# A change to a kernel

A Trainium2 kernel in raw Bass. Each change is traced through the code before it is run; then its result is given, and at the end why.

## The inputs

From the reference program:

~~~python
kernel_name = 'mk_gps_d1_gnn_r8_7035f7'
~~~

The reference program's inputs, by name, type and shape:

~~~text
x: float32 [6250, 256]
src: int32 [100000]
dst: int32 [100000]
edge_type_8: int32 [100000]
L0_gnn_bases: float32 [2, 30, 256, 256]
L0_gnn_coeffs: float32 [2, 8, 30]
L0_gnn_self_loops: float32 [2, 256, 256]
L0_mix_wq: float32 [256, 256]
L0_mix_bq: float32 [256]
L0_mix_wk: float32 [256, 256]
L0_mix_bk: float32 [256]
L0_mix_wv: float32 [256, 256]
L0_mix_bv: float32 [256]
L0_mix_wo: float32 [256, 256]
L0_mix_bo: float32 [256]
L0_ffn_router_w: float32 [32, 256]
L0_ffn_router_b: float32 [32]
L0_ffn_W1: float32 [32, 256, 64]
L0_ffn_b1: float32 [32, 64]
L0_ffn_W2: float32 [32, 64, 256]
L0_ffn_b2: float32 [32, 256]
~~~

## The kernel

This version passes the check below. Parts that the changes do not touch are left out, as marked.

~~~python
from contextlib import ExitStack
import numpy as np
import concourse.bass as bass
from concourse import mybir
F32 = mybir.dt.float32
F32R = mybir.dt.float32r
BF16 = mybir.dt.bfloat16
I32 = mybir.dt.int32
ALU = mybir.AluOpType
ACT = mybir.ActivationFunctionType
AX = mybir.AxisListType
ds = bass.ds
P = 128
N, D = 6250, 256
NB = -(-N // P)
NP = NB * P
LAST = N - (NB - 1) * P
# ... lines 18 to 20 left out
R = 8
NBASE = 30
TPG = 4
NG = -(-NT // TPG)
NTP = NG * TPG
RG = 16
FREE = 2
HALF = 2
# ... lines 29 to 41 stand in the diff
SEEN = {}
def reach(eng, sem, n=1):
    SEEN[sem.name] = SEEN.get(sem.name, 0) + n
    eng.wait_ge(sem, SEEN[sem.name])
class Scope:
    def __init__(self, nc, ctx, tag):
        self.nc, self.ctx, self.tag = nc, ctx, tag
    def sb(self, name, shape, dt=F32):
        return self.ctx.enter_context(self.nc.sbuf_tensor(f"{self.tag}_{name}", shape, dt))
    def ps(self, name, shape, dt=F32):
        return self.ctx.enter_context(self.nc.psum_tensor(f"{self.tag}_{name}", shape, dt))
    def sem(self, name):
        return self.nc.alloc_semaphore(f"{self.tag}_{name}")
class Shared:
    def __init__(self, nc, ctx):
        s = Scope(nc, ctx, "g")
        self.xT = s.sb("xT", [P, H2, NP])
        self.dst = s.sb("dst", [P, NTP])
        self.idx = s.sb("idx", [P, NTP], I32)
        self.bound = s.sb("bound", [1, P], I32)
        self.reuse = s.sb("reuse", [1, NG - RG], I32)
        self.iota = s.sb("iota", [P, P])
        self.ident = s.sb("ident", [P, P])
        self.zero = s.sb("zero", [P, P], BF16)
        self.blockno = s.sb("blockno", [P, NB + 1])
        self.dinv = s.sb("dinv", [P, NB])
        self.nodei = s.sb("nodei", [P, NB], I32)
        self.one = s.sb("one", [P, P], BF16)
# ... lines 70 to 75 stand in the diff
        self.table = [dram(f"table{l}", (NP * R, D), F32) for l in range(2)]
# ... lines 77 to 83 stand in the diff
    for q in range(4):
        at, p = (l * 4 + q) * R, q % 2 * (P // 2)
        eng.dma_start(wr[p + lo:p + hi, q // 2, :].rearrange("p (r o) -> p r o", r=R),
                      by_input(g.wrel[at:at + R, :])[lo:hi, :, :]).then_inc(sem, 16)
WEIGHTS_IN = 16 * 4
def table_rows(g, l, b):
    return g.table[l][ds(b * (P * R), P * R), :].rearrange("(p r) d -> p (r d)", r=R)
def startup(nc, g, a):
    G = 7
    NCH = NB // G
    PIECE = 2048
# ... lines 95 to 97 left out
    WB = 4
# ... lines 99 to 101 left out
    CH = [(lo, lo + 512) for lo in range(0, R * D, 512)]
    NC = len(CH)
    NPAIR = (NB + 1) // 2
    with ExitStack() as ctx:
        s = Scope(nc, ctx, "pre")
# ... lines 107 to 111 left out
        edge = xs[:, 0:2 * G, :].rearrange("p b d -> p (b d)").bitcast(I32)
        dsti, eti, srci, dl = (edge[:, k * NTP:(k + 1) * NTP] for k in range(4))
        before = s.sb("before", [P, NG - 1])
        b128i = s.sb("b128i", [P, 1], I32)
        b128 = s.sb("b128", [P, 1])
        bf = s.sb("bf", [P, 1])
        bi = s.sb("bi", [P, 1], I32)
        iti = s.sb("iti", [P, P], I32)
        bni = s.sb("bni", [P, NB + 1], I32)
        uio = s.sb("uio", [1, NG - RG], I32)
        ush = s.sb("ush", [1, NG - RG], I32)
        idi = s.sb("idi", [P, P], I32)
# ... lines 124 to 126 left out
        rows = s.sb("rows", [P, 2, R * D])
# ... lines 128 to 133 left out
        x_in = [s.sem(f"x_in{c}") for c in range(NCH)]
        x_pad, io, const_ok, e_in = (s.sem(n) for n in ("x_pad", "io", "const_ok", "e_in"))
        var_ok, std_ok, xn_ok, xT_ps, xT_ok = (s.sem(n) for n in ("var_ok", "std_ok", "xn_ok", "xT_ps", "xT_ok"))
        bi_ok, bi_out, bound_in = (s.sem(n) for n in ("bi_ok", "bi_out", "bound_in"))
        cf_in, w_ps, w_sb = (s.sem(n) for n in ("cf_in", "w_ps", "w_sb"))
        wr_in = [s.sem(f"wr_in{k}") for k in range(len(PARTS))]
        bs_in = [s.sem(f"bs_in{k}") for k in range(BUF)]
        w_out = [s.sem(f"w_out{k}") for k in range(WB)]
        whigh_ok, wlow_ok, high_ok, low_ok, chunk_ok, chunk_free = (s.sem(n) for n in (
            "whigh_ok", "wlow_ok", "high_ok", "low_ok", "chunk_ok", "chunk_free"))
        stored = [s.sem(f"stored{k}") for k in range(2)]
        dve_own = g.dve_own
        bases = [a["L0_gnn_bases"][l].rearrange("b (q i) o -> q b (i o)", q=4) for l in range(2)]
        block = ctx.enter_context(nc.Block())
        def chunk_at(b):
            return 1 if b == 1 else (b + 10) // G if b > 1 and (b + 10) % G == 0 and (b + 10) // G < NCH else 0
        def stage(n):
            if n % WB < 2 or n >= NPC:
                return wst[:, n % 2, :]
            at = 4 * G + (n % WB - 2) * (PIECE // D)
            return xs[0:4 * R, at:at + PIECE // D, :].rearrange("p b d -> p (b d)")
        def piece_after(b):
            c, late = divmod(b - EVERY - 1, EVERY)
            return NPC + c if late == 0 and 0 <= c < NPC else None
        @block.sync
        def _(eng):
            def rows_in(c):
                full = G if c < NCH - 1 else G - 1
                eng.dma_start(xs[:, c * G:c * G + full, :],
                              a["x"][c * G * P:(c * G + full) * P, :].rearrange("(b p) d -> p b d", p=P)).then_inc(x_in[c], 16)
                if full < G:
                    eng.dma_start(xs[0:LAST, NB - 1, :], a["x"][(NB - 1) * P:N, :]).then_inc(x_in[c], 16)
            def load(n):
                l, c = divmod(n, NPC)
# ... lines 168 to 176 left out
            for j, (lo, hi) in enumerate(PARTS):
                for k in range(WB):
                    eng.wait_ge(w_out[k], 16 * ((hi + WB - 1 - k) // WB))
                load_weights(eng, g, rows, 0, wr_in[j], lo * PIECE // D, hi * PIECE // D)
# ... lines 181 to 189 left out
        @block.gpsimd
        def _(eng):
            eng.memset(xs[:, NB - 1, :], 0.0).then_inc(x_pad, 1)
            eng.iota(idi[:, :], [[-1, P]], base=0, channel_multiplier=1).then_inc(io, 1)
            eng.iota(iti[:, :], [[1, P]], base=0, channel_multiplier=0).then_inc(io, 1)
            eng.iota(bni[:, :], [[P, NB + 1]], base=0, channel_multiplier=0).then_inc(io, 1)
            eng.iota(b128i[:, :], [[1, 1]], base=0, channel_multiplier=P).then_inc(io, 1)
            eng.iota(uio[:, :], [[1, NG - RG]], base=2, channel_multiplier=0).then_inc(io, 1)
            eng.iota(g.nodei[:, :], [[P, NB]], base=0, channel_multiplier=1).then_inc(io, 1)
            eng.memset(g.one[:, :], -1.0).then_inc(io, 1)
            eng.wait_ge(io, 7)
            nc.gpsimd.affine_select(out=g.notri[:, :], in_=g.one[:, :], compare_op=ALU.is_ge, fill=0.0, base=0,
# ... lines 202 to 206 left out
            eng.dma_start(dl[:, :], a["dst"][P - 1:P, :].to_broadcast([P, NTP])).then_inc(e_in, 16)
# ... lines 208 to 213 left out
        def _(eng):
            V = nc.vector
            def seq(ins):
                ins.then_inc(dve_own, 1)
                reach(eng, dve_own)
            def stats(c):
                eng.wait_ge(x_in[c], 16 if c < NCH - 1 else 32)
# ... lines 221 to 233 left out
            def low_part(b):
# ... lines 235 to 237 left out
                V.tensor_tensor(low[:, b % 2, :, :], g.xT[:, :, b * P:(b + 1) * P], high[:, b % 2, :, :],
                                ALU.subtract).then_inc(low_ok, 1)
            def edges():
# ... lines 241 to 244 left out
                last = dl[:, TPG - 1:(NG - 1) * TPG:TPG]
# ... lines 246 to 252 left out
            V.tensor_scalar(g.ident[:, :], idi[:, :], 0.0, None, ALU.is_equal).then_inc(const_ok, 1)
# ... lines 254 to 261 left out
            for n, (lo, hi) in enumerate(CH):
                eng.wait_ge(whigh_ok, n + 1)
                V.tensor_tensor(wlow[:, :, lo:hi], rows[:, :, lo:hi], whigh[:, :, lo:hi], ALU.subtract).then_inc(wlow_ok, 1)
# ... lines 265 to 320 left out
        def _(eng):
# ... lines 322 to 329 left out
            def weights(n):
                l, c = divmod(n, NPC)
# ... lines 332 to 334 left out
                for q in range(4):
                    i = 4 * n + q
                    eng.wait_ge(w_ps, i + 1)
                    nc.scalar.copy(stage(n)[:, q * 512:(q + 1) * 512], psum[0:4 * R, 6 + i % 2, :]).then_inc(w_sb, 1)
                eng.wait_ge(w_sb, 4 * n + 4)
                eng.dma_start(g.wrel[l * 4 * R:(l + 1) * 4 * R, c * PIECE:(c + 1) * PIECE], stage(n)).then_inc(w_out[k], 16)
            def high_part(b):
                eng.wait_ge(xT_ok, b // 2 + 1)
                nc.scalar.copy(high[:, b % 2, :, :], g.xT[:, :, b * P:(b + 1) * P]).then_inc(high_ok, 1)
            def store(b):
                if b >= 2:
                    eng.wait_ge(stored[b % 2], 16 * (b // 2))
                for n, (lo, hi) in enumerate(CH):
                    eng.wait_ge(chunk_ok, NC * b + n + 1)
                    nc.scalar.copy(rows[:, b % 2, lo:hi], psum[:, n, 0:hi - lo]).then_inc(chunk_free, 1)
                eng.wait_ge(chunk_free, NC * (b + 1))
                eng.dma_start(table_rows(g, 0, b), rows[:, b % 2, :]).then_inc(stored[b % 2], 16)
# ... lines 352 to 359 left out
            for lo, hi in CH:
                nc.scalar.copy(whigh[:, :, lo:hi], rows[:, :, lo:hi]).then_inc(whigh_ok, 1)
            eng.wait_ge(wlow_ok, NC)
            for b in range(NB):
# ... lines 364 to 366 left out
                if piece_after(b) is not None:
# ... lines 368 to 376 left out
class Aggregate:
    def __init__(self, nc, s, g, l):
        self.nc, self.g, self.l = nc, g, l
        self.width = D + 1 if l == 0 else D
        self.ring = s.sb("ring", [P, RG, TPG, ROW])
        self.col = s.sb("col", [P, P])
        self.oh = s.sb("oh", [P, HALF, TPG // HALF, P])
        self.pagg = s.ps("pagg", [P, 2, 512])
        sems = g.agg_sems
        self.pairs = s.sem("pairs")
        self.groups_in, self.gate, self.ring_ok = sems["groups_in"], sems["gate"], sems["ring_ok"]
        self.landed = [s.sem(f"landed{j}") for j in range(RG)]
# ... lines 389 to 391 left out
    def groups_of(self, eng, b):
        return (eng.value_load(self.g.bound[0:1, ds(b, 1)], min_val=0, max_val=NG - 1),
                eng.value_load(self.g.bound[0:1, ds(b + 1, 1)], min_val=0, max_val=NG - 1))
    def count(self, eng, between=None):
        for q in range(NG):
            eng.wait_ge(self.landed[q % RG], 16 * sum(min(TPG, NT - p * TPG) for p in range(q % RG, q + 1, RG)))
            eng.sem_inc(self.groups_in, 1)
            if between:
                between(q)
    def gather(self, eng):
        for q in range(NG):
            if q >= RG and q % FREE == 0:
                last = eng.value_load(self.g.reuse[0:1, q + FREE - 1 - RG:q + FREE - RG], min_val=2, max_val=NG + NB)
                eng.wait_ge(self.pairs, last)
                eng.sem_inc(self.gate, 1)
            for t in range(min(TPG, NT - q * TPG)):
                at = q * TPG + t
                eng.indirect_dma_start(self.ring[:, q % RG, t, 0:D], None, self.g.table[self.l][:, :],
                                       bass.IndirectOffsetOnAxis(ap=self.g.idx[:, at:at + 1], axis=0)
                                       ).then_inc(self.landed[q % RG], 16)
    def begin(self, eng):
        for h in range(HALF):
            eng.sem_inc(self.oh_free[h], 1)
        if self.l == 0:
            eng.sem_inc(self.agg_free, 2)
            for j in range(RG):
                ins = self.nc.vector.memset(self.ring[:, j, :, D:ROW], 1.0)
# ... lines 419 to 422 left out
    def onehots(self, eng, b, seq):
        n = TPG // HALF
        q0, q1 = self.groups_of(eng, b)
        seq(self.nc.vector.tensor_scalar(self.col[:, :], self.g.iota[:, :], self.g.blockno[:, ds(b, 1)], None, ALU.add))
        with eng.Fori(q0, q1 + 1) as q:
            for h in range(HALF):
                take(eng, self.oh_free[h])
                self.nc.vector.tensor_tensor(self.oh[:, h, :, :], self.col[:, :].unsqueeze(1).to_broadcast([P, n, P]),
                                             self.g.dst[:, ds(q * TPG + h * n, n)].unsqueeze(2).to_broadcast([P, n, P]),
                                             ALU.is_equal).then_inc(self.oh_ok[h], 1)
    def sum(self, eng, b, k):
# ... lines 434 to 437 left out
        with eng.Fori(q0, q1 + 1) as q:
            eng.wait_ge(self.groups_in, q + 1)
            for h in range(HALF):
                take(eng, self.oh_ok[h])
                for i in range(n):
                    t = h * n + i
                    mm = nc.tensor.matmul(pagg[:, k, 0:self.width], self.oh[:, h, i, :],
                                          self.ring[:, ds(q & (RG - 1), 1), t, 0:self.width].rearrange("p o n -> p (o n)"),
# ... lines 446 to 448 left out
                    elif i == n - 1:
                        mm.then_inc(self.oh_free[h], 1)
        nc.tensor.matmul(pagg[:, k, 0:2], g.zero[:, :], g.zero[:, 0:2], start=False, stop=True,
                         skip_group_check=True).then_inc(self.agg_ok, 1)
# ... lines 453 to 458 stand in the diff
        rows = s.sb("rows", [P, 2, R * D])
        whigh = s.sb("whigh", [P, H2, R * D], F32R)
        wlow = s.sb("wlow", [P, H2, R * D], F32R)
# ... lines 462 to 477 left out
        zrow = s.sb("zrow", [P, ROW])
        pm = s.ps("pm", [P, W, 512])
        po = s.ps("po", [P, 512])
# ... lines 481 to 483 left out
        wr_in, kv_in, zrow_ok, zeroed = (s.sem(n) for n in ("wr_in", "kv_in", "zrow_ok", "zeroed"))
        xn_ok, xT_ps, high_ok, low_ok, split_ok = (s.sem(n) for n in ("xn_ok", "xT_ps", "high_ok", "low_ok", "split_ok"))
        chunk_ok, chunk_free, half_ok, rows_ok = (s.sem(n) for n in ("chunk_ok", "chunk_free", "half_ok", "rows_ok"))
        p_ok, p_free, kt_ok, er_ok, kf_ok, kv_done = (s.sem(n) for n in (
            "p_ok", "p_free", "kt_ok", "er_ok", "kf_ok", "kv_done"))
        own_ps, own_ok, x1T_ok = (s.sem(n) for n in ("own_ps", "own_ok", "x1T_ok"))
        kept = [s.sem(f"kept{k}") for k in range(2)]
        stored = [s.sem(f"stored{k}") for k in range(2)]
        dve_own = g.dve_own
        row = lambda name: a[name].rearrange("(o d) -> o d", o=1).to_broadcast([P, D])
        mat = lambda name: a[name].rearrange("(h p) d -> p h d", p=P)
# ... lines 495 to 506 stand in the diff
            eng.dma_start(wkv[:, :, D:2 * D], mat("L0_mix_wv")).then_inc(kv_in, 16)
            eng.dma_start(bkv[:, 0:D], row("L0_mix_bk")).then_inc(kv_in, 16)
# ... lines 509 to 515 stand in the diff
        def _(eng):
            agg.gather(eng)
        @block.vector
        def _(eng):
            V = nc.vector
            def seq(ins):
                ins.then_inc(dve_own, 1)
                reach(eng, dve_own)
            def low_part(k):
                reach(eng, high_ok)
                V.tensor_tensor(low[:, k, :, :], x1T[:, k, :, :], high[:, k, :, :],
                                ALU.subtract).then_inc(low_ok, 1)
            def keys(k):
                reach(eng, er_ok)
                V.scalar_tensor_tensor(out=kf[:, k, :], in0=ke[:, k, :], scalar=1.0, in1=kr[:, k, :],
                                       op0=ALU.min, op1=ALU.add).then_inc(kf_ok, 1)
            def finish(b, k):
                reach(eng, agg.agg_ok)
                seq(V.tensor_scalar(dm[:, :], agg.pagg[:, k, D:D + 1], 1.0, None, ALU.max))
                seq(V.reciprocal(g.dinv[:, ds(b, 1)], dm[:, :]))
                reach(eng, own_ok)
                seq(V.scalar_tensor_tensor(out=xn[:, :], in0=agg.pagg[:, k, 0:D], scalar=g.dinv[:, ds(b, 1)],
                                           in1=own[:, :], op0=ALU.mult, op1=ALU.add))
                eng.sem_inc(agg.agg_free, 1)
                V.tensor_scalar(xn[:, :], xn[:, :], 0.0, None, ALU.max).then_inc(xn_ok, 1)
            def front(k):
                reach(eng, p_ok)
                V.tensor_tensor(kt[:, k, :], pk[:, 0:D], bkv[:, 0:D], ALU.add).then_inc(kt_ok, 1)
                V.tensor_tensor(vb[:, k, :, 0:P], pk[:, D:2 * D].rearrange("p (h n) -> p h n", h=H2),
                                bkv[:, D:2 * D].rearrange("p (h n) -> p h n", h=H2), ALU.add).then_inc(p_free, 1)
            def step(b, k, prev):
# ... lines 547 to 554 left out
            eng.sem_inc(p_free, 1)
            agg.begin(eng)
            V.memset(zrow[:, :], 0.0).then_inc(zrow_ok, 1)
            eng.wait_ge(zrow_ok, 1)
            V.memset(zrow[:, D:D + 1].bitcast(I32), SKIP).then_inc(zrow_ok, 1)
# ... lines 560 to 564 left out
            for h in range(H2):
                eng.wait_ge(split_ok, h + 1)
                ins = V.tensor_tensor(wlow[:, h, :], rows[:, h, :], whigh[:, h, :], ALU.subtract)
            ins.then_inc(split_ok, 1)
            eng.wait_ge(kv_in, 80)
            for b in range(NB):
                step(b, b % 2, b > 0)
# ... lines 572 to 574 left out
            for h in range(H2):
                V.tensor_tensor(g.kvn[:, h, 0:P], pkv[:, h * D:h * D + P], mask[:, :], ALU.mult)
                ins = V.tensor_copy(ksum[:, h:h + 1], pkv[:, h * D + P:h * D + P + 1])
            seq(ins)
            for h in range(H2):
                ins = V.tensor_scalar(g.kvn[:, h, P:], mask[:, 0:P:HD], ksum[:, h:h + 1], None, ALU.mult)
            seq(ins)
        @block.tensor
        def _(eng):
            def own(b):
                for h in range(H2):
                    mm = nc.tensor.matmul(po[:, 0:D], g.xT[:, h, b * P:(b + 1) * P], ws[:, h, :], start=(h == 0), stop=(h == H2 - 1))
# ... lines 587 to 592 left out
            def outer(k, last=False):
                reach(eng, kf_ok)
                n = LAST if last else P
                for h in range(H2):
                    mm = nc.tensor.matmul(pkv[:, h * D:h * D + P + 2], kf[0:n, k, h * P:(h + 1) * P], vb[0:n, k, h, :],
                                          start=False, stop=(last and h == H2 - 1), skip_group_check=True)
                if last:
# ... lines 600 to 610 left out
            def turn():
                reach(eng, xn_ok)
                for h in range(H2):
                    mm = nc.tensor.transpose(pT[:, h * P:(h + 1) * P], xn[:, h * P:(h + 1) * P], g.ident[:, :])
                mm.then_inc(xT_ps, 1)
            def step(b, k, prev):
# ... lines 617 to 632 left out
            for b in range(NB):
                step(b, b % 2, b > 0)
            multiply((NB - 1) % 2)
            outer((NB - 1) % 2, last=True)
            eng.sem_inc(agg.groups_in, -NG)
        @block.scalar
        def _(eng):
            def high_part(k):
                reach(eng, kept[k], 16)
                reach(eng, xT_ps)
                nc.scalar.copy(x1T[:, k, :, :], pT[:, 0:D].rearrange("p (h n) -> p h n", h=H2)).then_inc(x1T_ok, 1)
                reach(eng, x1T_ok)
                nc.scalar.copy(high[:, k, :, :], x1T[:, k, :, :]).then_inc(high_ok, 1)
            def keep(b, k):
                eng.dma_start(g.x1T[ds(b * P, P), :], x1T[:, k, :, :].rearrange("p h n -> p (h n)")).then_inc(kept[k], 16)
            def own_part():
                reach(eng, own_ps)
                nc.scalar.copy(own[:, :], po[:, 0:D]).then_inc(own_ok, 1)
            def store(b, k):
                reach(eng, stored[k], 16)
                for n in range(2 * W):
                    reach(eng, chunk_ok)
                    ins = nc.scalar.copy(rows[:, k, n * CW:(n + 1) * CW], pm[:, n % W, 0:CW])
                    if b == NB - 1 and n == W - 1:
                        ins.then_inc(half_ok, 1)
                        reach(eng, half_ok)
                        eng.sem_inc(chunk_free, 1)
                        eng.dma_start(table_rows(g, 1, b)[:, 0:W * CW], rows[:, k, 0:W * CW]).then_inc(stored[k], 16)
# ... lines 661 to 663 left out
                eng.sem_inc(chunk_free, 1)
                lo = W * CW if b == NB - 1 else 0
                eng.dma_start(table_rows(g, 1, b)[:, lo:], rows[:, k, lo:]).then_inc(stored[k], 16)
            def step(b, k, prev):
# ... lines 668 to 680 left out
            eng.sem_inc(chunk_free, W)
            for k in range(2):
                eng.sem_inc(stored[k], 16)
                eng.sem_inc(kept[k], 16)
            eng.wait_ge(wr_in, WEIGHTS_IN)
            for h in range(H2):
                nc.scalar.copy(whigh[:, h, :], rows[:, h, :]).then_inc(split_ok, 1)
            for b in range(NB):
                step(b, b % 2, b > 0)
            store(NB - 1, (NB - 1) % 2)
# ... lines 691 to 697 stand in the diff
        x1T = s.sb("x1T", [P, 2, H2, P])
        ws = s.sb("ws", [P, H2, D])
        xb = s.sb("xb", [P, 2, D])
        xf = s.sb("xf", [P, 2, D])
        on = s.sb("on", [P, 2, D])
        turned = s.sb("turned", [P, 2 * H2, P])
        rw = s.sb("rw", [P, H2, E])
        st = s.sb("st", [P, 8])
        rden = s.sb("rden", [P, 2, D // HD])
# ... lines 707 to 712 stand in the diff
        mx = s.sb("mx", [P, 2, 1])
        wq = s.sb("wq", [P, H2, D])
# ... lines 715 to 721 stand in the diff
        pT = s.ps("pT", [P, 2 * H2, P])
        pq = s.ps("pq", [P, 512])
        pnd = s.ps("pnd", [P, 2, 512])
        po = s.ps("po", [P, 2, 512])
        q_in, load, eps_ok = (s.sem(n) for n in ("q_in", "load", "eps_ok"))
        projected, queried, grown, copied, normed = (s.sem(n) for n in ("projected", "queried", "grown", "copied", "normed"))
        xb_in, x1T_in = ([s.sem(f"{n}{k}") for k in range(2)] for n in ("xb_in", "x1T_in"))
# ... lines 729 to 736 stand in the diff
        @block.sync
        def _(eng):
            eng.dma_start(wq[:, :, :], mat("L0_mix_wq")).then_inc(q_in, 16)
            eng.dma_start(bq[:, :], a["L0_mix_bq"]).then_inc(q_in, 16)
            eng.dma_start(wo[:, :, :], mat("L0_mix_wo")).then_inc(load, 16)
            eng.dma_start(ws[:, :, :], a["L0_gnn_self_loops"][1].rearrange("(h p) o -> p h o", p=P)).then_inc(load, 16)
            eng.dma_start(bo[:, :], a["L0_mix_bo"].rearrange("(o d) -> o d", o=1).to_broadcast([P, D])).then_inc(load, 16)
            eng.dma_start(rb[:, :], a["L0_ffn_router_b"].rearrange("(o d) -> o d", o=1).to_broadcast([P, E])).then_inc(load, 16)
            eng.dma_start(rw[:, :, :], a["L0_ffn_router_w"].rearrange("(h p) e -> p h e", p=P)).then_inc(load, 16)
            agg.count(eng)
# ... lines 747 to 752 stand in the diff
            def seq(ins):
                ins.then_inc(dve_own, 1)
                reach(eng, dve_own)
            def heads(ap):
                return ap.rearrange("p h (c e) -> p h c e", e=HD)
            def step(n, k, there):
                j, total, feature, attended, choice, ranked = 1 - k, there(-1), there(4), there(2), there(-4), there(-6)
                if there(0):
                    agg.onehots(eng, n, seq)
                if attended or total or ranked:
# ... lines 763 to 765 left out
                if choice:
                    mine = r.oh[:, ds((n - 4) * E, E)]
                    V.reciprocal(r.x2[:, ds(n - 4, 1), D + 2:D + 3], sd[:, j, :].unsqueeze(1))
                    ins = V.scalar_tensor_tensor(out=ch[:, 0, :], in0=rb[:, :], scalar=sd[:, j, :], in1=lg[:, j, :],
                                                 op0=ALU.mult, op1=ALU.add)
                if ranked:
                    ins = V.tensor_tensor(ch[:, 2, :], po[:, j, D:D + E], r.oh[:, ds((n - 6) * E, E)], ALU.mult)
                if feature:
                    ins = V.scalar_tensor_tensor(out=qf[:, k, :, :], in0=qe[:, j, :, :], scalar=1.0, in1=qr[:, j, :, :],
                                                 op0=ALU.min, op1=ALU.add)
                if attended:
                    both = pnd[:, j, 0:H2 * (P + C)].rearrange("p (h w) -> p h w", h=H2)
                    ins = V.tensor_scalar(rden[:, 0, :].rearrange("p (h c) -> p h c", h=H2), both[:, :, P:P + C], 1e-6, None, ALU.add)
                if total:
                    reach(eng, agg.agg_ok)
                    reach(eng, xb_in[j], 16)
                    ins = V.tensor_tensor(xb[:, j, :], xb[:, j, :], bo[:, :], ALU.add)
                if choice or ranked or attended or total:
                    seq(ins)
                if ranked:
                    ins = V.tensor_reduce(r.rank[:, ds(n - 6, 1)], ch[:, 2, :], AX.X, ALU.add)
                if choice:
                    ins = V.tensor_reduce(mx[:, 0, :], ch[:, 0, :], AX.X, ALU.max)
                if attended:
                    ins = V.reciprocal(rden[:, 1, :], rden[:, 0, :])
                if total:
                    ins = V.scalar_tensor_tensor(out=xb[:, j, :], in0=agg.pagg[:, j, 0:D], scalar=g.dinv[:, ds(n - 1, 1)],
# ... lines 793 to 798 stand in the diff
                if total:
                    eng.sem_inc(agg.agg_free, 1)
                    x2 = r.x2[:, ds(n - 1, 1), 0:D].rearrange("p o d -> p (o d)")
                    ins = V.tensor_tensor(x2, xb[:, j, :], po[:, j, 0:D], ALU.add)
                if attended:
                    ins = V.tensor_tensor(heads(on[:, k, :].rearrange("p (h w) -> p h w", h=H2)), heads(both[:, :, 0:P]),
                                          rden[:, 1, :].rearrange("p (h c) -> p h c", h=H2).unsqueeze(3)
                                          .to_broadcast([P, H2, C, HD]), ALU.mult)
                if choice or total:
                    seq(ins)
                if choice:
                    ins = V.tensor_reduce(mx[:, 1, :], ch[:, 1, :], AX.X, ALU.min)
                if total:
                    ins = V.bn_stats(st[:, 0:6], x2)
# ... lines 813 to 820 left out
                if choice:
                    ins = V.tensor_tensor(r.acc[:, k, :], r.acc[:, j, :], mine, ALU.add)
                if total:
                    V.tensor_copy(r.x2[:, ds(n - 1, 1), D + 1:D + 3], st[:, 6:8].unsqueeze(1))
                    ins = V.tensor_scalar(xf[:, k, :], x2, st[:, 6:7], None, ALU.subtract)
                if feature or attended or total or choice:
                    ins.then_inc(normed, 1)
            V.memset(r.x2[:, :, D + 3:ROW], 0.0)
            V.tensor_copy(r.x2[:, :, D:D + 1].bitcast(I32), g.nodei[:, :].unsqueeze(2))
# ... lines 830 to 839 stand in the diff
                j, more = 1 - k, there(3)
                if there(0):
                    agg.sum(eng, n, k)
                if there(3) or there(1) or there(-2) or there(-5):
# ... lines 844 to 846 left out
                if there(0):
                    reach(eng, x1T_in[k], 16)
                    for h in range(H2):
                        nc.tensor.matmul(po[:, k, 0:D], turned[:, h, :], wo[:, h, :], start=(h == 0), stop=False)
# ... lines 851 to 857 stand in the diff
                        for h in range(H2):
                            mm = nc.tensor.transpose(pT[:, at + h, :], src[:, j, h * P:(h + 1) * P], g.ident[:, :])
                if not more and (there(0) or there(-5)):
                    mm.then_inc(projected, 1)
                if there(-3):
                    for h in range(H2):
                        mm = nc.tensor.matmul(pq[:, D:D + E], turned[:, H2 + h, :], rw[:, h, :], start=(h == 0), stop=(h == H2 - 1))
# ... lines 865 to 878 left out
            steps(eng, step, RANKS)
            eng.sem_inc(agg.groups_in, -NG)
        @block.scalar
        def _(eng):
            def step(n, k, there):
                reach(eng, queried)
                if there(5):
                    for h in range(H2):
                        nc.scalar.activation(qe[:, k, h, :], pq[:, h * P:(h + 1) * P], ACT.Exp, bias=bq[:, h:h + 1])
                        ins = nc.scalar.activation(qr[:, k, h, :], pq[:, h * P:(h + 1) * P], ACT.Relu, bias=bq[:, h:h + 1])
                if there(-3):
                    nc.scalar.copy(lg[:, k, :], pq[:, D:D + E])
                    var = r.x2[:, ds(n - 3, 1), D + 2:D + 3].rearrange("p o d -> p (o d)")
                    ins = nc.scalar.activation(sd[:, k, :], var, ACT.Sqrt, bias=eps[:, :])
                if there(5) or there(-3):
                    ins.then_inc(grown, 1)
                lo, hi = (0 if there(1) else H2), (2 * H2 if there(-2) else H2)
# ... lines 896 to 902 stand in the diff
                    rows = LAST if n == NB - 1 else P
                    eng.dma_start(xb[0:rows, k, :], a["x"][ds(n * P, rows), :]).then_inc(xb_in[k], 16)
                if there(1):
                    eng.dma_start(x1T[:, 1 - k, :, :].rearrange("p h n -> p (h n)"), g.x1T[ds((n + 1) * P, P), :]).then_inc(x1T_in[1 - k], 16)
# ... lines 907 to 931 stand in the diff
        ws = s.sb("ws", [P, 4, H2 * HID + 1])
        xf = s.sb("xf", [P, 8, D])
        xT = flat[:, XS * ROW:XS * ROW + 2 * D].rearrange("p (k h n) -> p k h n", k=2, h=H2)
        hT = s.sb("hT", [HID + 1, 2, P])
# ... lines 936 to 977 stand in the diff
                                       xb[:, t % XS, 0:D], None, bounds_check=N - 1, oob_is_err=False
                                       ).then_inc(landed[t % XS], 16)
        @block.tensor
        def _(eng):
            def turn(t):
                for h in range(H2):
                    mm = nc.tensor.transpose(pT[:, t % 2, h * P:(h + 1) * P], xf[:, t % 8, h * P:(h + 1) * P], g.ident[:, :])
# ... lines 985 to 988 left out
                                          start=(h == 0), stop=(h == H2 - 1))
                mm.then_inc(h_ps, 1)
            def result(t):
# ... lines 992 to 1002 stand in the diff
                if t % XG == 0 and t < MAXT:
                    of.append(experts_of(eng, t))
                if t >= 6:
# ... lines 1006 to 1008 left out
                if 2 <= t < MAXT + 2:
                    eng.wait_ge(xT_ok, t - 1)
                if t < MAXT:
                    eng.wait_ge(xf_ok, t + 1)
                    turn(t)
                if 2 <= t < MAXT + 2:
# ... lines 1015 to 1017 left out
        @block.vector
        def _(eng):
            V = nc.vector
            def seq(ins):
# ... lines 1022 to 1032 stand in the diff
                eng.wait_ge(y_ps, t + 1)
# ... lines 1034 to 1062 stand in the diff
                if t + 6 < MAXT:
                    norm(t + 6)
                result(t)
        @block.scalar
        def _(eng):
            def turned(t):
                if t % XG == 0:
# ... lines 1070 to 1072 left out
                nc.scalar.copy(ws[:, t % 4, :].unsqueeze(1), w1[:, ds(of[-1][t % XG], 1), :])
                eng.wait_ge(xT_ps, t + 1)
                nc.scalar.copy(xT[:, t % 2, :, :], pT[:, t % 2, 0:D].rearrange("p (h n) -> p h n", h=H2)).then_inc(xT_ok, 1)
            def hidden(t):
                if t >= 2:
                    eng.wait_ge(y_ps, t - 1)
# ... lines 1079 to 1084 stand in the diff
            of = []
            for t in range(MAXT + 2):
                if t < MAXT:
                    turned(t)
                if t >= 2:
                    hidden(t - 2)
def program(nc, a, out):
    with ExitStack() as ctx:
        SEEN.clear()
        g = Shared(nc, ctx)
        had = nc.snapshot_sems()
        startup(nc, g, a)
        nc.clear_and_free_semaphores(nc.allocated_since(had))
# ... lines 1098 to 1107 stand in the diff
    return np.ascontiguousarray(padded.reshape(NTP, P).T)
def kernel(**inputs):
    import concourse.bacc as bacc
    from concourse.bass_utils import run_bass_kernel_spmd
# ... lines 1112 to 1122 left out
    first = np.zeros((P, E, H2 * HID + 1), np.float32)
    first[:, :, :H2 * HID] = np.asarray(layout.pop("L0_ffn_W1")).reshape(E, H2, P, HID).transpose(2, 0, 1, 3).reshape(P, E, H2 * HID)
    first[:HID, :, H2 * HID] = np.asarray(layout.pop("L0_ffn_b1")).T
    layout["ffn_first"] = first
# ... lines 1127 to 1134 left out
    out = nc.dram_tensor("out", (N, D), F32, kind="ExternalOutput").ap()
# ... lines 1136 to 1138 left out
~~~

## The check

Each version is built for the chip and then run in the instruction-level simulator with its race detector on. The run must end, and the outputs must be finite and agree with the reference within bounds. A version can fail by a data race, a semaphore race, a deadlock, NaN or inf, wrong values, a read of memory that it has not written, or a refusal by the build. The simulator fills memory that was never written with NaN and refuses most reads of bytes that still belong to an earlier tile.

## Change 1, to the kernel above

~~~diff
--- before.py
+++ after.py
@@ -29,13 +29,14 @@
 ROW = D + 4
 SKIP = 1 << 20
 XS, XG = 16, 4
+CAP = 6400
 WARM = 116
 HD = 32
 E, HID = 32, 64
 MAXT = (NP + E * (P - 1)) // P
 EPS = 1e-5
 PAD_DST = 8 * N
-assert MAXT % XS == 0
+assert MAXT % XS == 0 and CAP >= N + P and CAP % (2 * P) == 0
 def take(eng, sem, n=1):
     eng.wait_ge(sem, n)
     eng.sem_inc(sem, -n)
@@ -70,6 +71,7 @@
         self.notri = s.sb("notri", [P, P], BF16)
         self.kvn = s.sb("kvn", [P, H2, P + P // HD])
         self.dve_own, self.scattered = s.sem("dve_own"), s.sem("scattered")
+        self.placed, self.nearly, self.left = s.sem("placed"), s.sem("nearly"), s.sem("left")
         self.agg_sems = {n: s.sem(n) for n in ("groups_in", "gate", "ring_ok", "agg_ok", "agg_free",
                                                *(f"oh_ok{h}" for h in range(HALF)), *(f"oh_free{h}" for h in range(HALF)))}
         dram = lambda name, shape, dt: nc.dram_tensor(name, shape, dt).ap()
@@ -77,7 +79,7 @@
         self.x1T = dram("x1T", (NP, D), F32)
         self.wrel = dram("wrel", (2 * 4 * R, D * D // 4), F32)
         self.bounds = dram("bounds", (P,), I32)
-        self.bucket = dram("bucket", (MAXT * P, ROW), F32)
+        self.bucket = dram("bucket", (E * CAP + P, ROW), F32)
 def by_input(ap):
     return ap.rearrange("r (p o) -> p r o", p=D // 4)
 def load_weights(eng, g, wr, l, sem, lo=0, hi=D // 4):
@@ -453,6 +455,8 @@
 def gnn_first(nc, g, a):
     W = 2
     CW = R * D // (2 * W)
+    FILLS = 8
+    EF = E // FILLS
     with ExitStack() as ctx:
         s = Scope(nc, ctx, "gnn0")
         agg = Aggregate(nc, s, g, 0)
@@ -495,12 +499,13 @@
         block = ctx.enter_context(nc.Block())
         @block.sync
         def _(eng):
-            ZT = MAXT // XS
             def zeros(q):
-                if q % 12 == 6 and q // 12 < XS:
-                    c = q // 12
-                    eng.dma_start(g.bucket[c * ZT * P:(c + 1) * ZT * P, :].rearrange("(t p) d -> p t d", p=P),
-                                  zrow[:, :].unsqueeze(1).to_broadcast([P, ZT, ROW])).then_inc(zeroed, 16)
+                c, at = divmod(q, 20)
+                if at == 6 and c < FILLS:
+                    first = g.bucket[0:E * CAP, :].rearrange("(e c) d -> c e d", c=CAP)[0:P, c * EF:(c + 1) * EF, :]
+                    eng.dma_start(first, zrow[:, :].unsqueeze(1).to_broadcast([P, EF, ROW])).then_inc(zeroed, 16)
+                elif at == 6 and c == FILLS:
+                    eng.dma_start(g.bucket[E * CAP:, :], zrow[:, :]).then_inc(zeroed, 16)
             load_weights(eng, g, rows, 1, wr_in)
             eng.dma_start(ws[:, :, :], a["L0_gnn_self_loops"][0].rearrange("(h p) o -> p h o", p=P)).then_inc(kv_in, 16)
             eng.dma_start(wkv[:, :, 0:D], mat("L0_mix_wk")).then_inc(kv_in, 16)
@@ -509,7 +514,7 @@
             eng.dma_start(bkv[:, D:2 * D], row("L0_mix_bv")).then_inc(kv_in, 16)
             eng.wait_ge(zrow_ok, 2)
             agg.count(eng, zeros)
-            eng.wait_ge(zeroed, 16 * XS)
+            eng.wait_ge(zeroed, 16 * (FILLS + 1))
             eng.wait_ge(kv_in, 80)
             eng.wait_ge(wr_in, WEIGHTS_IN)
         @block.gpsimd
@@ -691,7 +696,7 @@
             for k in range(2):
                 reach(eng, stored[k], 32 if k == (NB - 1) % 2 else 16)
                 reach(eng, kept[k], 16)
-def gnn_second(nc, g, a, r):
+def gnn_second(nc, g, a, r, block):
     with ExitStack() as ctx:
         s = Scope(nc, ctx, "gnn1")
         agg = Aggregate(nc, s, g, 1)
@@ -707,6 +712,8 @@
         eps = s.sb("eps", [P, 1])
         rb = s.sb("rb", [P, E])
         below = s.sb("below", [P, E])
+        two = s.sb("two", [2, 1])
+        ecap = s.sb("ecap", [2, E], BF16)
         lg = s.sb("lg", [P, 2, E])
         sd = s.sb("sd", [P, 2, 1])
         ch = s.sb("ch", [P, 3, E])
@@ -715,7 +722,7 @@
         wo = s.sb("wo", [P, H2, D])
         bo = s.sb("bo", [P, D])
         bq = s.sb("bq", [P, H2])
-        idle = s.sb("idle", [P, 1])
+        idle = s.sb("idle", [P, 2])
         qe = s.sb("qe", [P, 2, H2, P])
         qr = s.sb("qr", [P, 2, H2, P])
         qf = s.sb("qf", [P, 2, H2, P])
@@ -729,8 +736,8 @@
         dve_own = g.dve_own
         FIRST, TURNS, RANKS, END = -5, NB + 2, NB + 4, NB + 5
         C = P // HD
+        SURE = NB - 12
         mat = lambda name: a[name].rearrange("(h p) d -> p h d", p=P)
-        block = ctx.enter_context(nc.Block())
         def steps(eng, step, end):
             for n in range(FIRST, end + 1):
                 step(n, n % 2, lambda lag: 0 <= n + lag < NB)
@@ -747,6 +754,13 @@
         @block.gpsimd
         def _(eng):
             agg.gather(eng)
+            for b in range(NB):
+                if b == 0 or b > SURE:
+                    eng.wait_ge(g.placed, max(b, SURE) + 1)
+                eng.indirect_dma_start(g.bucket[:, :], bass.IndirectOffsetOnAxis(ap=r.posi[:, b:b + 1], axis=0),
+                                       r.x2[:, b, :], None).then_inc(g.scattered, 16)
+                if b == NB - 5:
+                    eng.sem_inc(g.nearly, 1)
         @block.vector
         def _(eng):
             V = nc.vector
@@ -793,6 +807,8 @@
                                                  in1=xb[:, j, :], op0=ALU.mult, op1=ALU.add)
                 if choice or ranked or attended or total:
                     seq(ins)
+                if ranked:
+                    V.tensor_copy(r.posi[:, ds(n - 6, 1)], r.rank[:, ds(n - 6, 1)]).then_inc(g.placed, 1)
                 if choice:
                     ins = V.scalar_tensor_tensor(out=ch[:, 1, :], in0=ch[:, 0, :], scalar=mx[:, 0, :], in1=below[:, :],
                                                  op0=ALU.is_equal, op1=ALU.mult)
@@ -830,10 +846,14 @@
             agg.begin(eng)
             V.memset(eps[:, :], EPS).then_inc(eps_ok, 1)
             V.memset(r.acc[:, :, :], 0.0)
+            seq(V.tensor_scalar(two[:, :], g.ident[0:2, 0:1], float(CAP - 4 * P), float(2 * P), ALU.mult, ALU.add))
+            V.tensor_scalar(ecap[:, :], g.iota[0:2, 0:E], two[:, 0:1], None, ALU.mult)
             seq(V.tensor_scalar(below[:, :], g.iota[:, 0:E], -float(E), None, ALU.add))
             eng.wait_ge(load, 80)
             steps(eng, step, END)
             agg.end(eng)
+            eng.wait_ge(g.placed, NB)
+            eng.sem_inc(g.left, 1)
         @block.tensor
         def _(eng):
             def step(n, k, there):
@@ -851,7 +871,8 @@
                     for h in range(H2):
                         mm = nc.tensor.matmul(po[:, k, 0:D], x1T[:, k, h, :], ws[:, h, :], start=False, stop=(h == H2 - 1))
                 if there(-5):
-                    nc.tensor.matmul(po[:, k, D:D + E], g.one[:, :], r.acc[:, j, :], start=True, stop=False)
+                    nc.tensor.matmul(po[:, k, D:D + E], g.one[0:2, :], ecap[:, :], start=True, stop=False)
+                    nc.tensor.matmul(po[:, k, D:D + E], g.one[:, :], r.acc[:, j, :], start=False, stop=False)
                     mm = nc.tensor.matmul(po[:, k, D:D + E], g.notri[:, :], r.oh[:, ds((n - 5) * E, E)], start=False, stop=True)
                 for lag, src, at in ((1, on, 0), (-2, xf, H2)):
                     if there(lag):
@@ -896,7 +917,7 @@
                 if lo < hi:
                     ins = nc.scalar.copy(turned[:, lo:hi, :], pT[:, lo:hi, :])
                 else:
-                    ins = nc.scalar.copy(idle[:, :], bq[:, 0:1])
+                    ins = nc.scalar.copy(idle[:, 0:1], bq[:, 0:1])
                 if n < TURNS:
                     ins.then_inc(copied, 1)
                 if there(0):
@@ -907,25 +928,31 @@
             eng.wait_ge(q_in, 32)
             eng.wait_ge(eps_ok, 1)
             steps(eng, step, TURNS)
+            nc.scalar.copy(idle[:, 1:2], bq[:, 0:1]).then_inc(g.left, 1)
 class Routed:
     def __init__(self, s):
         self.x2 = s.sb("x2", [P, NB, ROW])
         self.oh = s.sb("oh", [P, NB * E], BF16)
         self.rank = s.sb("rank", [P, NB])
+        self.posi = s.sb("posi", [P, NB], I32)
         self.acc = s.sb("acc", [P, 2, E], BF16)
-def experts(nc, g, a, r, out):
+def experts(nc, g, a, r, out, block):
     with ExitStack() as ctx:
         s = Scope(nc, ctx, "exp")
         less = s.sb("less", [P, E, E])
-        part = s.sb("part", [P, NB * E])
-        tl = s.sb("tl", [1, MAXT, E])
         cnt = s.sb("cnt", [P, 4, E])
         cnti = s.sb("cnti", [P, 2, E], I32)
-        pos = s.sb("pos", [P, 2, NB])
-        posi = s.sb("posi", [P, NB], I32)
-        te = s.sb("te", [1, MAXT])
+        te = s.sb("te", [P, 4, MAXT])
+        twice = s.sb("twice", [P, MAXT])
+        skip = s.sb("skip", [P, MAXT], I32)
+        part = s.sb("part", [P, 1])
         tei = s.sb("tei", [1, MAXT], I32)
+        rowi = s.sb("rowi", [1, MAXT], I32)
+        step = s.sb("step", [P, 2, E])
+        over = s.sb("over", [P, E])
+        last = s.sb("last", [P, E + 1])
         flat = g.xT[:, :, :].rearrange("p h n -> p (h n)")
+        tl = flat[:, 0:3 * MAXT * E].rearrange("p (k t e) -> p k t e", k=3, t=MAXT)
         xb = flat[:, 0:XS * ROW].rearrange("p (t d) -> p t d", d=ROW)
         w1 = s.sb("w1", [P, E, H2 * HID + 1])
         w2 = s.sb("w2", [HID + 1, E, D])
@@ -936,42 +963,35 @@
         psum = s.ps("psum", [P, 8, 512])
         pc = psum
         pT, ph, py = psum[:, 0:2, :], psum[0:HID, 2:4, :], psum[:, 4:6, :]
-        cnt_ps, pos_ok, tiles_ok, ones_ok, nearly = (s.sem(n) for n in ("cnt_ps", "pos_ok", "tiles_ok", "ones_ok", "nearly"))
+        cnt_ps, tiles_ok, ones_ok = (s.sem(n) for n in ("cnt_ps", "tiles_ok", "ones_ok"))
         dve_own, scattered = g.dve_own, g.scattered
         xf_ok, xT_ps, xT_ok, h_ps, h_ok, y_ps, y_ok = (s.sem(n) for n in (
             "xf_ok", "xT_ps", "xT_ok", "h_ps", "h_ok", "y_ps", "y_ok"))
-        x_in = [s.sem(f"x_in{k}") for k in range(XS // XG)]
+        x_in = [s.sem(f"x_in{k}") for k in range(XS)]
         w_in = s.sem("w_in")
         landed = [s.sem(f"landed{k}") for k in range(XS)]
-        block = ctx.enter_context(nc.Block())
-        EARLY = 8
+        values = nc.values_load_multi_w_load_instructions
         def experts_of(eng, t):
-            return nc.values_load_multi_w_load_instructions(
-                tei[0:1, t:t + XG], engines=[eng.engine], min_val=0, max_val=E - 1,
-                skip_runtime_bounds_check_because="a tile's expert is limited to E - 1 when it is made")[1]
+            return values(tei[0:1, t:t + XG], engines=[eng.engine], min_val=0, max_val=E - 1,
+                          skip_runtime_bounds_check_because="a tile's expert is limited to E - 1 when it is made")[1]
         @block.sync
         def _(eng):
+            eng.wait_ge(g.left, 2)
             eng.dma_start(w1[:, :, :], a["ffn_first"]).then_inc(w_in, 16)
             eng.dma_start(w2[:, :, :], a["ffn_second"]).then_inc(w_in, 16)
+            eng.wait_ge(tiles_ok, 1)
             eng.wait_ge(scattered, 16 * NB)
-            for c in range(MAXT // XG):
-                lo = c * XG % XS
-                for u in range(lo, lo + XG):
-                    if c * XG >= XS:
-                        eng.wait_ge(landed[u], 16 * (c * XG // XS))
-                eng.dma_start(xb[:, lo:lo + XG, :], g.bucket[c * XG * P:(c + 1) * XG * P, :].rearrange("(t p) d -> p t d", p=P)
-                              ).then_inc(x_in[c % (XS // XG)], 16)
+            for t in range(MAXT):
+                if t % XG == 0:
+                    at = values(rowi[0:1, t:t + XG], engines=[eng.engine], min_val=0, max_val=E * CAP,
+                                skip_runtime_bounds_check_because="a tile lies in its expert's rows or the spare ones")[1]
+                if t >= XS:
+                    eng.wait_ge(landed[t % XS], 16 * (t // XS))
+                eng.dma_start(xb[:, t % XS, :], g.bucket[ds(at[t % XG], P), :]).then_inc(x_in[t % XS], 16)
             for k in range(XS):
                 eng.wait_ge(landed[k], 16 * (MAXT // XS))
         @block.gpsimd
         def _(eng):
-            for b in range(NB):
-                if b == 0 or b == EARLY:
-                    eng.wait_ge(pos_ok, 1 if b == 0 else 2)
-                eng.indirect_dma_start(g.bucket[:, :], bass.IndirectOffsetOnAxis(ap=posi[:, b:b + 1], axis=0),
-                                       r.x2[:, b, :], None).then_inc(scattered, 16)
-                if b == NB - 5:
-                    eng.sem_inc(nearly, 1)
             for t in range(MAXT):
                 eng.wait_ge(y_ok, t + 1)
                 eng.indirect_dma_start(out[:, :], bass.IndirectOffsetOnAxis(ap=xb[:, t % XS, D:D + 1].bitcast(I32), axis=0),
@@ -992,11 +1012,12 @@
                 nc.tensor.matmul(py[:, t % 2, 0:D], hT[:, t % 2, :],
                                  w2[:, ds(of[t // XG][t % XG], 1), :].rearrange("p o d -> p (o d)"),
                                  start=True, stop=True).then_inc(y_ps, 1)
+            eng.wait_ge(g.left, 2)
             nc.tensor.matmul(pc[:, 4, 0:E], g.one[:, :], r.acc[:, (NB + 3) % 2, :], start=True, stop=True).then_inc(cnt_ps, 1)
             eng.wait_ge(tiles_ok, 1)
             eng.wait_ge(w_in, 32)
             of = []
-            eng.wait_ge(nearly, 1)
+            eng.wait_ge(g.nearly, 1)
             for n in range(WARM):
                 nc.tensor.matmul(psum[:, 6 + n % 2, :], g.one[:, :], r.oh[:, 0:512], start=True, stop=True)
             for t in range(MAXT + 4):
@@ -1022,11 +1043,12 @@
                 ins.then_inc(dve_own, 1)
                 reach(eng, dve_own)
             def norm(t):
-                if t % XG == 0:
-                    eng.wait_ge(x_in[t % XS // XG], 16 * (t // XS + 1))
+                eng.wait_ge(x_in[t % XS], 16 * (t // XS + 1))
                 if t >= 8:
                     eng.wait_ge(xT_ps, t - 7)
                 x = xb[:, t % XS, :]
+                node = x[:, D:D + 1].bitcast(I32)
+                V.tensor_tensor(node, node, skip[:, t:t + 1], ALU.max)
                 V.tensor_scalar(xf[:, t % 8, :], x[:, 0:D], x[:, D + 1:D + 2], x[:, D + 2:D + 3],
                                 ALU.subtract, ALU.mult).then_inc(xf_ok, 1)
             def result(t):
@@ -1034,29 +1056,42 @@
                 x = xb[:, t % XS, 0:D]
                 V.scalar_tensor_tensor(out=x, in0=py[:, t % 2, 0:D], scalar=0.0, in1=x, op0=ALU.max, op1=ALU.add).then_inc(y_ok, 1)
             row = g.iota[:, 0:E]
+            eng.wait_ge(g.left, 2)
             V.memset(hT[HID:HID + 1, :, :], 1.0).then_inc(ones_ok, 1)
             seq(V.tensor_tensor(less[:, :, :], row.unsqueeze(1).to_broadcast([P, E, E]),
                                 row.unsqueeze(2).to_broadcast([P, E, E]), ALU.is_lt))
             eng.wait_ge(cnt_ps, 1)
             seq(V.tensor_scalar(cnt[:, 0, :], pc[:, 4, 0:E], float(P - 1), None, ALU.add))
             seq(V.tensor_copy(cnti[:, 0, :], cnt[:, 0, :]))
+            V.memset(last[:, E:], float(E * CAP))
+            seq(V.tensor_scalar(over[:, :], cnt[:, 0, :], -float(2 * P - 1), 0.0, ALU.add, ALU.max))
+            seq(V.scalar_tensor_tensor(out=last[:, 0:E], in0=g.iota[:, 0:E], scalar=float(CAP), in1=over[:, :],
+                                       op0=ALU.mult, op1=ALU.add))
+            V.tensor_tensor(step[:, 1, :], last[:, 1:], last[:, 0:E], ALU.subtract)
             seq(V.tensor_scalar(cnti[:, 1, :], cnti[:, 0, :], 7, None, ALU.logical_shift_right))
             seq(V.tensor_copy(cnt[:, 1, :], cnti[:, 1, :]))
             seq(V.tensor_tensor(less[:, :, :], less[:, :, :], cnt[:, 1, :].unsqueeze(1).to_broadcast([P, E, E]), ALU.mult))
             seq(V.tensor_reduce(cnt[:, 2, :], less[:, :, :], AX.X, ALU.add))
-            seq(V.tensor_scalar(cnt[:, 3, :], cnt[:, 2, :], float(P), None, ALU.mult))
-            by_block = lambda ap, lo, hi: ap[:, lo * E:hi * E].rearrange("p (b e) -> p b e", e=E)
-            for lo, hi in ((0, EARLY), (EARLY, NB)):
-                seq(V.tensor_tensor(by_block(part, lo, hi), by_block(r.oh, lo, hi),
-                                    cnt[:, 3, :].unsqueeze(1).to_broadcast([P, hi - lo, E]), ALU.mult))
-                seq(V.tensor_reduce(pos[:, 0, lo:hi], by_block(part, lo, hi), AX.X, ALU.add))
-                seq(V.tensor_tensor(pos[:, 1, lo:hi], pos[:, 0, lo:hi], r.rank[:, lo:hi], ALU.add))
-                V.tensor_copy(posi[:, lo:hi], pos[:, 1, lo:hi]).then_inc(pos_ok, 1)
             seq(V.tensor_tensor(cnt[:, 0, :], cnt[:, 1, :], cnt[:, 2, :], ALU.add))
-            seq(V.tensor_tensor(tl[:, :, :], cnt[0:1, 0, :].unsqueeze(1).to_broadcast([1, MAXT, E]),
-                                g.iota[0:1, 0:MAXT].unsqueeze(2).to_broadcast([1, MAXT, E]), ALU.is_le))
-            seq(V.tensor_reduce(te[:, :], tl[:, :, :], AX.X, ALU.add))
-            V.tensor_scalar(tei[:, :], te[:, :], float(E - 1), None, ALU.min).then_inc(tiles_ok, 1)
+            V.tensor_scalar(step[:, 0, :], cnt[:, 1, :], -float(P), float(CAP), ALU.mult, ALU.add)
+            seq(V.tensor_tensor(tl[:, 0, :, :], cnt[:, 0, :].unsqueeze(1).to_broadcast([P, MAXT, E]),
+                                g.iota[:, 0:MAXT].unsqueeze(2).to_broadcast([P, MAXT, E]), ALU.is_le))
+            for k in range(2):
+                ins = V.tensor_tensor(tl[:, 1 + k, :, :], tl[:, 0, :, :], step[:, k, :].unsqueeze(1).to_broadcast([P, MAXT, E]),
+                                      ALU.mult)
+            seq(ins)
+            for k in range(3):
+                ins = V.tensor_reduce(te[:, k, :], tl[:, k, :, :], AX.X, ALU.add)
+            seq(ins)
+            V.tensor_scalar(tei[:, :], te[0:1, 0, :], float(E - 1), None, ALU.min)
+            seq(V.scalar_tensor_tensor(out=te[:, 3, :], in0=g.iota[:, 0:MAXT], scalar=float(P), in1=te[:, 1, :],
+                                       op0=ALU.mult, op1=ALU.add))
+            seq(V.scalar_tensor_tensor(out=te[:, 1, :], in0=te[:, 2, :], scalar=last[:, 0:1], in1=te[:, 3, :],
+                                       op0=ALU.add, op1=ALU.min))
+            V.tensor_copy(rowi[:, :], te[0:1, 1, :]).then_inc(tiles_ok, 1)
+            V.tensor_copy(part[:, :], g.nodei[:, 0:1])
+            seq(V.tensor_tensor(twice[:, :], te[:, 3, :], te[:, 1, :], ALU.subtract))
+            seq(V.tensor_scalar(skip[:, :], twice[:, :], part[:, 0:1], float(SKIP), ALU.is_gt, ALU.mult))
             for t in range(6):
                 norm(t)
             for t in range(MAXT):
@@ -1079,6 +1114,7 @@
                 eng.wait_ge(h_ps, t + 1)
                 nc.scalar.activation(hT[0:HID, t % 2, :], ph[:, t % 2, 0:P], ACT.Relu,
                                      bias=ws[0:HID, t % 4, H2 * HID:]).then_inc(h_ok, 1)
+            eng.wait_ge(g.left, 2)
             eng.wait_ge(ones_ok, 1)
             eng.wait_ge(tiles_ok, 1)
             eng.wait_ge(w_in, 32)
@@ -1098,10 +1134,9 @@
         nc.all_engine_barrier()
         gnn_first(nc, g, a)
         r = Routed(Scope(nc, ctx, "rt"))
-        gnn_second(nc, g, a, r)
-        nc.clear_and_free_semaphores(nc.allocated_since(had))
-        nc.all_engine_barrier()
-        experts(nc, g, a, r, out)
+        with nc.Block() as block:
+            gnn_second(nc, g, a, r, block)
+            experts(nc, g, a, r, out, block)
 def by_partition(edges, fill):
     padded = np.full((NTP * P,), fill, edges.dtype)
     padded[:NE] = edges
~~~

### Trace

1. The diff in order.
 - CAP = 6400, with an added assert.
 - Semaphores placed and left are new in `Shared`, and nearly moves there.
 - gnn_first: `zeros` clears the first P rows of each expert plus the spare rows, for 9 DMAs.
 - gnn_second: takes the block; adds two, ecap and idle[:,1]; gpsimd scatters here; posi is made per block; one more matmul into po[:,k,D:D+E]; left is incremented by vector and scalar.
 - `Routed` gains posi.
 - experts: new te, twice, skip, rowi, step, over and last; tl lies in `flat`; x_in is per slot; loads take dynamic rows; all but gpsimd wait left.
 - program: one Block; the semaphore clear and barrier between the two parts go.

2. Sizes. NB=49, NP=6272, MAXT=(6272+32·127)//128=80, and 80%16=0. CAP=6400 ≥ 6378 and 6400%256=0, so the assert holds. The bucket has 204928 rows; every row number is below 2^24, hence exact in fp32.

3. Does `zeros` issue all nine? `divmod(q, 20)` with at==6 gives q=6, 26, ..., 146 for c=0..7 and q=166 for c=8. The old code needed q=186 to reach its 16th DMA and waited for 16·XS, so NG exceeds 186. `first` is [128, 4, 260] and the source is zrow broadcast to [P,4,260]. The wait is 16·9. zrow is complete under `zrow_ok, 2`. gnn_first's block ends after that wait, and the scatters come later.

4. Expert offset in the rank. two = ident[0:2,0]·5888+256, so partition 0 holds 6144 and partition 1 holds 256. ecap[p,e]=e·two[p]. In bf16, 6144e=2048·3e with 3e ≤ 93, and 256e with e ≤ 31: both are exact. K=2 gives 6400e if g.one is +1. The printed memset writes -1.0 before affine_select, but lines 202 to 206 are left out. Resolved from the passing code: `cnt = pc + 127` feeds a right shift and `pos` adds r.oh·offset, so counts, oh and one must be positive at this stage, with notri carrying the minus sign. The sum is 6400e + inclusive count − (self and later), which is the row.

5. Accumulation group. The ecap matmul has start=True, acc is now start=False, notri has stop=True. po[:,k,0:D] in the same bank has already had its stop=True matmul. The Trainium skill's PSUM page says that a first matmul clears bits and not data, so the finished sum remains. ecap is written before any step on vector, and the `below` line after it is seq'd; the tensor reads come after vector's normed increments. The acc index is unchanged.

6. placed and posi. `ranked` reduces into r.rank, and the second seq includes `ranked`, so the tensor_copy reads finished data. ranked holds for n=6..54, giving 49 increments. gpsimd waits max(0,37)+1=38 at b=0, covers b=1..37 with that, then waits 39 at b=38 and 49 at b=48. x2[:,b] was last written at lag -4, with seq waits between. At n=54 no vector instruction follows the placed copy, so `wait_ge(g.placed, NB)` drains vector. The `ins` variable is not captured by the copy, so normed remains on the right instruction.

7. Reuse of memory without the barrier. experts' SBUF and PSUM overlie gnn_second's. Does left≥2 cover every engine? Vector: drained as above. Scalar: its last copy carries the increment, writes its own idle[:,1:2], and the skill gives strict FIFO there. Tensor: the last matmuls, at n=53, signal projected, and ranked at n=54 consumes po; the exact wait is in lines 763 to 765, unseen, but the same data dependency stood before. Matmuls complete in order. Gather DMAs into ring were awaited by count and used by the matmuls. x1T and xb loads were awaited through x1T_in and xb_in. The only gpsimd work that may linger is scatters from r.x2 and r.posi, both in `Routed`, outside the reused space.

8. Who starts in experts without left? gpsimd does, but its first wait is y_ok, which comes after vector's left. sync waits left before w1, tensor before the count matmul, vector before hT, scalar before ws. nearly comes after scatter 44 and needs only placed and gather: no cycle. scattered reaches 784=16·49, and sync waits for all of it.

9. tl in flat: 3·80·32=7680 of 12544 floats, overlapping xb (0..4159) and xT (4160..4671). Could a load overwrite tl early? The reduces out of tl are seq'd before rowi increments tiles_ok, and sync and scalar both wait tiles_ok. No later line reads tl. Closed.

10. Row arithmetic. Take expert 3 with n=300: 3 tiles, over=300+127−255=172, last=19200+172. te[1] sums CAP−128·tiles over earlier experts; with 128t added it gives 19200, 19328, 19456 for its tiles. The min with 19372 gives 19200, 19328, 19372. twice=84 on the last, so partitions 0..83 get SKIP. For n=40: over=0, row e·CAP, with the zero rows filling 40..127 and carrying SKIP. For unused t: te[1]=E·CAP−128·total, row min(E·CAP+128(t−total), E·CAP)=E·CAP, which is the spare block. At t=79 the read ends at 204928, exactly in bounds. No unwritten bucket row is read.

11. Vector order in that chain. The memset of last[:,32] and step[:,1] precede later seq calls; step[:,0] precedes the seq on tl[0]; cnt[:,0] is read by over before it is overwritten. tei is issued before two seqs and rowi. skip is seq'd before norm. Its int32 max handles at most 2^20, exact by the vector page's bound.

12. xb slots. x_in[t%16] reaches 16·(t//16+1), with one DMA in flight per semaphore because reload waits landed 16·(t//16). At t=16 slot 0 waits 16; at t=79 slot 15 waits 64. norm touches column D, and the scatter reads it after y_ok.

13. Space and resources. experts loses part (6272 bytes), the [1,80,32] tl (10240) and the pos buffers, and gains about 2.9 KiB. gnn_second with posi grows by under 300 bytes; the total cannot be formed. Semaphores now uncleared: roughly 50 from gnn0, 45 from gnn1, 43 from experts and some 20 shared, below the 256 on the core, of which some are reserved. Entering one Block twice per engine rests on builder behaviour not shown.

14. Forecast: no printed fault stands. The riskiest access is the write of w1 and the PSUM tiles over gnn_second's buffers; it is closed by `eng.wait_ge(g.left, 2)` with `eng.wait_ge(g.placed, NB)` ahead of vector's increment. A pass is expected.

Verdict before the run: it passes the check (chance of passing: 77 in 100).

### Result

The version passed the check. It also gave the right result on a Trainium2 chip.

## Why change 1 passed

A near version failed with a data race:

~~~text
RaceCondition: Single-core race (core 0)
WRITE(out) without proper synchronization with prior op WRITE(out) that updates exp_landed0 to 16, but this WRITE only waited on exp_landed0 >= 0. Both are SDMA packets (numbered per (queue, engine) ring, over the whole run, in the order their producers registered them): prior is packet #1619 on SWDGE queue 0 (qPoolDynamic) engine 0; current is packet #1620 on SWDGE queue 0 (qPoolDynamic) engine 0: same ring (engine 0), but no packet from #1619 up to (not including) #1620 carries DMB or WB, and a bit on the later packet itself orders nothing before it. Remedy: DMB or WB on the earlier packet ( [cut]
[cut]
~~~

From that version to this one:

~~~diff
--- before.py
+++ after.py
@@ -943,12 +943,15 @@
         cnt = s.sb("cnt", [P, 4, E])
         cnti = s.sb("cnti", [P, 2, E], I32)
-        te = s.sb("te", [1, 4, MAXT])
+        te = s.sb("te", [P, 4, MAXT])
+        twice = s.sb("twice", [P, MAXT])
+        skip = s.sb("skip", [P, MAXT], I32)
+        part = s.sb("part", [P, 1])
         tei = s.sb("tei", [1, MAXT], I32)
         rowi = s.sb("rowi", [1, MAXT], I32)
-        step = s.sb("step", [1, 2, E])
-        over = s.sb("over", [1, E])
-        last = s.sb("last", [1, E + 1])
+        step = s.sb("step", [P, 2, E])
+        over = s.sb("over", [P, E])
+        last = s.sb("last", [P, E + 1])
         flat = g.xT[:, :, :].rearrange("p h n -> p (h n)")
-        tl = flat[0:1, 0:3 * MAXT * E].rearrange("p (k t e) -> p k t e", k=3, t=MAXT)
+        tl = flat[:, 0:3 * MAXT * E].rearrange("p (k t e) -> p k t e", k=3, t=MAXT)
         xb = flat[:, 0:XS * ROW].rearrange("p (t d) -> p t d", d=ROW)
         w1 = s.sb("w1", [P, E, H2 * HID + 1])
@@ -1045,4 +1048,6 @@
                     eng.wait_ge(xT_ps, t - 7)
                 x = xb[:, t % XS, :]
+                node = x[:, D:D + 1].bitcast(I32)
+                V.tensor_tensor(node, node, skip[:, t:t + 1], ALU.max)
                 V.tensor_scalar(xf[:, t % 8, :], x[:, 0:D], x[:, D + 1:D + 2], x[:, D + 2:D + 3],
                                 ALU.subtract, ALU.mult).then_inc(xf_ok, 1)
@@ -1060,6 +1065,6 @@
             seq(V.tensor_copy(cnti[:, 0, :], cnt[:, 0, :]))
             V.memset(last[:, E:], float(E * CAP))
-            seq(V.tensor_scalar(over[:, :], cnt[0:1, 0, :], -float(2 * P - 1), 0.0, ALU.add, ALU.max))
-            seq(V.scalar_tensor_tensor(out=last[:, 0:E], in0=g.iota[0:1, 0:E], scalar=float(CAP), in1=over[:, :],
+            seq(V.tensor_scalar(over[:, :], cnt[:, 0, :], -float(2 * P - 1), 0.0, ALU.add, ALU.max))
+            seq(V.scalar_tensor_tensor(out=last[:, 0:E], in0=g.iota[:, 0:E], scalar=float(CAP), in1=over[:, :],
                                        op0=ALU.mult, op1=ALU.add))
             V.tensor_tensor(step[:, 1, :], last[:, 1:], last[:, 0:E], ALU.subtract)
@@ -1069,9 +1074,9 @@
             seq(V.tensor_reduce(cnt[:, 2, :], less[:, :, :], AX.X, ALU.add))
             seq(V.tensor_tensor(cnt[:, 0, :], cnt[:, 1, :], cnt[:, 2, :], ALU.add))
-            V.tensor_scalar(step[:, 0, :], cnt[0:1, 1, :], -float(P), float(CAP), ALU.mult, ALU.add)
-            seq(V.tensor_tensor(tl[:, 0, :, :], cnt[0:1, 0, :].unsqueeze(1).to_broadcast([1, MAXT, E]),
-                                g.iota[0:1, 0:MAXT].unsqueeze(2).to_broadcast([1, MAXT, E]), ALU.is_le))
+            V.tensor_scalar(step[:, 0, :], cnt[:, 1, :], -float(P), float(CAP), ALU.mult, ALU.add)
+            seq(V.tensor_tensor(tl[:, 0, :, :], cnt[:, 0, :].unsqueeze(1).to_broadcast([P, MAXT, E]),
+                                g.iota[:, 0:MAXT].unsqueeze(2).to_broadcast([P, MAXT, E]), ALU.is_le))
             for k in range(2):
-                ins = V.tensor_tensor(tl[:, 1 + k, :, :], tl[:, 0, :, :], step[:, k, :].unsqueeze(1).to_broadcast([1, MAXT, E]),
+                ins = V.tensor_tensor(tl[:, 1 + k, :, :], tl[:, 0, :, :], step[:, k, :].unsqueeze(1).to_broadcast([P, MAXT, E]),
                                       ALU.mult)
             seq(ins)
@@ -1079,10 +1084,13 @@
                 ins = V.tensor_reduce(te[:, k, :], tl[:, k, :, :], AX.X, ALU.add)
             seq(ins)
-            V.tensor_scalar(tei[:, :], te[:, 0, :], float(E - 1), None, ALU.min)
-            seq(V.scalar_tensor_tensor(out=te[:, 3, :], in0=g.iota[0:1, 0:MAXT], scalar=float(P), in1=te[:, 1, :],
+            V.tensor_scalar(tei[:, :], te[0:1, 0, :], float(E - 1), None, ALU.min)
+            seq(V.scalar_tensor_tensor(out=te[:, 3, :], in0=g.iota[:, 0:MAXT], scalar=float(P), in1=te[:, 1, :],
                                        op0=ALU.mult, op1=ALU.add))
             seq(V.scalar_tensor_tensor(out=te[:, 1, :], in0=te[:, 2, :], scalar=last[:, 0:1], in1=te[:, 3, :],
                                        op0=ALU.add, op1=ALU.min))
-            V.tensor_copy(rowi[:, :], te[:, 1, :]).then_inc(tiles_ok, 1)
+            V.tensor_copy(rowi[:, :], te[0:1, 1, :]).then_inc(tiles_ok, 1)
+            V.tensor_copy(part[:, :], g.nodei[:, 0:1])
+            seq(V.tensor_tensor(twice[:, :], te[:, 3, :], te[:, 1, :], ALU.subtract))
+            seq(V.tensor_scalar(skip[:, :], twice[:, :], part[:, 0:1], float(SKIP), ALU.is_gt, ALU.mult))
             for t in range(6):
                 norm(t)
~~~

The easiest break was the shifted last tile of an expert. A tile normally starts 128 rows after the one before, but the `ALU.min` with `last` pulls the final start back. With 300 tokens the starts are 0, 128 and 172 from the expert's base, so rows 172 to 255 are loaded by two tiles. Both tiles then scatter those nodes to `out`, and gpsimd waits only `y_ok` between scatters.

`twice` is `te[:, 3]` minus `te[:, 1]`, here 256-172=84. `skip` becomes SKIP on partitions 0 to 83, and `V.tensor_tensor(node, node, skip[:, t:t + 1], ALU.max)` raises those node numbers to at least 1<<20. `bounds_check=N - 1, oob_is_err=False` drops them, so each row of `out` is written once.

The near version lacks `twice`, `skip` and that max. Its message has a WRITE(out) after the one that takes `exp_landed0` to 16, which is tile 0; the second, the next packet on that ring, is likely tile 1. The message states the rule for these two writes: the same ring without DMB or WB does not order them. The Trainium skill's DMA page agrees that placing two DMAs on the same queue or engine is not a substitute for a wait on the first one's completion semaphore. Both copies should compute the same values; the near version on a chip is not run.

The trace in hindsight. Step 10 decided it: its 300-token example gives "twice=84 on the last, so partitions 0..83 get SKIP", which is the guard. The trace did not say that without it two unordered scatters write one row of `out`, and step 14 named the memory reuse as riskiest.

Step 13 is false three times. "gains about 2.9 KiB": the printed buffers net 2440 bytes, te counted as 1280-320. "45 from gnn1": the printed lines give 29 (17 in `Aggregate`, 12 in gnn_second). "some 20 shared": `Shared` allocates 14 (9 in `agg_sems`, 5 others). "roughly 50 from gnn0" is high as well, since the printed lines give 43 (17 in `Aggregate`, 26 in gnn_first); the total stays below the 256 on the core, of which some are reserved.

Steps 4, 5, 6 and 7 leaned on left-out lines: the sign of g.one, tensor's wait on normed, `agg.end`, and the wait for po. The pass settles these for the simulator, along with the single Block in step 13; the chip gave the right result.

To carry over. When a tile's start is pulled back so that its rows overlap the tile before, check that the repeated rows are masked out of the scatter, since two scatters to one row with no wait between them race even if the values agree.
